# A change to a kernel

A Trainium2 kernel in Tile. Each change is traced through the code before it is run; then its result is given, and at the end why.

## The inputs

From the reference program:

~~~python
kernel_name = 'mk_adj_preln_d4_adj_512_17d222'
~~~

The reference program's inputs, by name, type and shape:

~~~text
x: float32 [128, 64, 512]
adj: float32 [128, 64, 64]
nodemask: float32 [128, 64]
L0_gnn_Wqk: float32 [512, 1024]
L0_gnn_Wv: float32 [512, 512]
L1_gnn_Wq_w: float32 [512, 512]
L1_gnn_Wq_b: float32 [512]
L1_gnn_Wk_w: float32 [512, 512]
L1_gnn_Wk_b: float32 [512]
L1_gnn_Wv_w: float32 [512, 512]
L1_gnn_Wv_b: float32 [512]
L2_gnn_Wq: float32 [512, 512]
L2_gnn_bq: float32 [512]
L2_gnn_Wk: float32 [512, 512]
L2_gnn_bk: float32 [512]
L2_gnn_Wv: float32 [512, 512]
L2_gnn_bv: float32 [512]
L2_gnn_Wo: float32 [512, 512]
L2_gnn_bo: float32 [512]
L3_gnn_Wv: float32 [512, 512]
L3_gnn_bv: float32 [512]
L3_gnn_aw: float32 [1024, 1]
L3_gnn_ab: float32 [1]
L3_gnn_Wk: float32 [3, 512, 512]
L3_gnn_bk: float32 [3, 512]
~~~

## The kernel

This version passes the check below. Parts that the changes do not touch are left out, as marked.

~~~python
from contextlib import ExitStack
import concourse.bass as bass
import concourse.tile as tile
from concourse import mybir
from concourse.masks import make_identity
from concourse._compat import with_exitstack
FP = mybir.dt.float32
AF = mybir.ActivationFunctionType
ALU = mybir.AluOpType
AX = mybir.AxisListType
P = 128
N = 64
D = 512
K = D // P
H = 8
TT = 2
T = TT * P
F = D // 2
EPS = 1e-5
@with_exitstack
def kernel_body(ctx: ExitStack, tc: tile.TileContext, a: dict, out: bass.AP):
    nc = tc.nc
    x_d, adj_d, adjT_d = a["x"], a["adj"], a["adjT"]
    n_tok = x_d.shape[0]
    n_blk = n_tok // T
    const = ctx.enter_context(tc.tile_pool(name="const", bufs=1))
    wpool = ctx.enter_context(tc.tile_pool(name="weights", bufs=1))
    big = ctx.enter_context(tc.tile_pool(name="big", bufs=2))
    med = ctx.enter_context(tc.tile_pool(name="med", bufs=3))
    snap = ctx.enter_context(tc.tile_pool(name="snap", bufs=2))
    small = ctx.enter_context(tc.tile_pool(name="small", bufs=3))
    ps_tr = ctx.enter_context(tc.tile_pool(name="ps_tr", bufs=2, space=bass.MemoryType.PSUM))
    ps_mm = ctx.enter_context(tc.tile_pool(name="ps_mm", bufs=4, space=bass.MemoryType.PSUM))
    ps_sc = ctx.enter_context(tc.tile_pool(name="ps_sc", bufs=2, space=bass.MemoryType.PSUM))
    def tokens(ap):
        return ap.rearrange("(t p) d -> p t d", p=P)
    def rows(b: int):
        return slice(b * T, (b + 1) * T)
    def load_x(b: int, source, stage: int):
        x = big.tile([P, TT, D], FP, tag="x", name=f"x{stage}_{b}", bufs=5)
        nc.sync.dma_start(x, tokens(source))
        return x
    def load_adjT(b: int, stage: int):
        adjT = med.tile([P, TT, N], FP, tag="adjT", name=f"adjT{stage}_{b}")
        nc.sync.dma_start(adjT, tokens(adjT_d[rows(b), :]))
        return adjT
    def load_adjq(b: int):
        adjq = med.tile([P, TT, 2, N], FP, tag="adjq", name=f"adjq_{b}")
        aq = adj_d[rows(b), :].rearrange("(t g q) j -> q t g j", g=2, q=N)
        for g in range(2):
            nc.sync.dma_start(adjq[g * N : (g + 1) * N], aq)
        return adjq
    B11, B21, B22, T1, T2, T4, T3 = range(7)
    quarters = ((B11, T3), (B21, B22))
    def slot(place: int, name: str):
        return wpool.tile([P, 7, 2, F], FP, tag=f"w{place}", name=name)
    sums_of_weights = ((T1, T3, B11), (T2, B22, T1), (T4, B21, T2), (T3, B22, T3))
    def formed(w, engine):
        for to, x, y in sums_of_weights:
            last = engine.tensor_tensor(w[:, to], w[:, x], w[:, y], ALU.subtract)
        return last
    chores = []
    def later(w):
        chores.extend((w, s) for s in sums_of_weights)
    def chore(n: int = 1):
        with tc.issue_after(behind[0].ins):
            for _ in range(min(n, len(chores))):
                w, (to, x, y) = chores.pop(0)
                nc.gpsimd.tensor_tensor(w[:, to], w[:, x], w[:, y], ALU.subtract)
    def fetched(name: str, place: int, queue):
        w = slot(place, name)
        for i in range(2):
            for j in range(2):
                queue.dma_start(
                    w[:, quarters[i][j]],
                    a[name][i * F : (i + 1) * F, j * F : (j + 1) * F].rearrange(
                        "(k p) o -> p k o", p=P
                    ),
                )
        return w
    def weight(name: str, place: int, queue):
        w = fetched(name, place, queue)
        formed(w, nc.gpsimd)
        return w
    def column(name: str):
        c = const.tile([P, K], FP, tag=name, name=name)
        nc.sync.dma_start(c, a[name])
        return c
    def row(name: str):
        r = const.tile([P, D], FP, tag=name, name=name)
        nc.sync.dma_start(r, a[name].to_broadcast([P, D]))
        return r
    def factor(ap, which: str, layer: int, queue):
        w = slot({"q": 4, "k": 5}[which], f"{which}_{layer}").rearrange("p s k o -> p (s k o)")
        w = [w[:, k * D : (k + 1) * D] for k in range(7)]
        for k in range(K):
            queue.dma_start(w[k], ap[k * P : (k + 1) * P, :])
        return w
    f0 = [
        factor(a["L0_Wqk"][:, i * D : (i + 1) * D], c, 0, queue)
        for i, (c, queue) in enumerate((("q", nc.scalar), ("k", nc.sync)))
    ]
    first = load_x(0, x_d[rows(0), :], 0), load_adjT(0, 0)
    mcol = const.tile([P, n_tok // P], FP, tag="mcol", name="mcol")
# ... lines 105 to 108 left out
    ident = const.tile([P, P], FP, tag="ident", name="ident")
    make_identity(nc, ident)
    ones_bd = const.tile([P, P], FP, tag="ones_bd", name="ones_bd")
    nc.gpsimd.memset(ones_bd, 0.0)
    eye = const.tile([P, N], FP, tag="eye", name="eye")
    for g in range(2):
        h = slice(g * N, (g + 1) * N)
        nc.vector.memset(ones_bd[h, h], 1.0)
        nc.vector.tensor_copy(eye[h, :], ident[h, h])
    neghalf = const.tile([P, TT], FP, tag="neghalf", name="neghalf")
    nc.gpsimd.memset(neghalf, -0.5)
    behind_norm = {}
    def norm(x, name: str):
        stats = small.tile([P, TT, 6], FP, tag="stats", name=f"stats_{name}")
        mv = small.tile([P, TT, 2], FP, tag="mv", name=f"mv_{name}")
# ... lines 124 to 126 left out
        ve = small.tile([P, TT], FP, tag="ve", name=f"ve_{name}")
        nc.vector.tensor_scalar(ve, mv[:, :, 1], EPS, None, ALU.add)
        rstd = small.tile([P, TT], FP, tag="rstd", name=f"rstd_{name}")
        by_rows = nc.gpsimd.tensor_tensor(rstd, ve, neghalf, ALU.pow)
        nmr = small.tile([P, TT], FP, tag="nmr", name=f"nmr_{name}")
# ... lines 132 to 134 left out
        behind_norm.setdefault(0, (by_rows, scaled))
        hs = []
        for t in range(TT):
            h = med.tile([P, D], FP, tag="h", name=f"h_{name}_{t}", bufs=6)
            hs.append(h)
            nc.scalar.activation(
                h, x[:, t, :], AF.Relu, bias=nmr[:, t : t + 1], scale=rstd[:, t : t + 1]
            )
        return hs
    def transposed(hs, name: str):
        hT = big.tile([P, K, T], FP, tag="hT", name=f"hT_{name}")
        for t, h in enumerate(hs):
            pt = ps_tr.tile([P, K, P], FP, tag="tr", name=f"tr_{name}_{t}")
            for k in range(K):
                nc.tensor.transpose(pt[:, k, :], h[:, k * P : (k + 1) * P], ident)
            ht = hT[:, :, t * P : (t + 1) * P]
            if t % 2:
                nc.scalar.copy(ht, pt)
            else:
                nc.vector.tensor_copy(ht, pt)
        return hT
    def norm_T(x, name: str):
        hs = norm(x, name)
        return hs, transposed(hs, name)
    kept_ab, kept_p = [None], [None]
    behind = [None]
    def sums(hT, name: str, places=("S", "S")):
        A11, A12, A21, A22 = (
            hT[:, j * 2 : (j + 1) * 2, i * P : (i + 1) * P] for i in range(2) for j in range(2)
        )
        (S1, S2), (S3, S4) = (
            (s[:, 0], s[:, 1])
            for s in (
                med.tile([P, 2, 2, P], FP, tag=tag, name=f"S{i}_{name}", bufs=6 if tag == "S" else 3)
                for i, tag in enumerate(places)
            )
        )
        nc.gpsimd.tensor_tensor(S1, A21, A22, ALU.add)
        nc.gpsimd.tensor_tensor(S2, S1, A11, ALU.subtract)
        nc.gpsimd.tensor_tensor(S4, A12, S2, ALU.subtract)
        behind[0] = nc.gpsimd.tensor_tensor(S3, A11, A21, ALU.subtract)
        return {1: (A11, B11), 4: (A22, T4), 5: (S1, T1), 6: (S2, T2),
                2: (A12, B21), 3: (S4, B22), 7: (S3, T3)}
    class Product:
        def __init__(self, name: str, feature_major: bool = False):
            self.name, self.feature_major = name, feature_major
            ab = ps_mm.tile([P, 2, F], FP, tag="mm", name=f"ab_{name}")
            dc = ps_mm.tile([P, 2, F], FP, tag="mm", name=f"dc_{name}")
            self.a, self.b, self.d, self.c = ab[:, 0], ab[:, 1], dc[:, 0], dc[:, 1]
            self.begun = set()
        def add(self, which: int, ops, w, last: bool = True):
# ... lines 186 to 190 left out
            for k in range(2):
                if self.feature_major:
                    for m in range(2):
                        nc.tensor.matmul(
                            dst[:, m * P : (m + 1) * P],
                            w[:, place, k, m * P : (m + 1) * P], left[:, k, :],
                            start=key not in self.begun, stop=last and k == 1, skip_group_check=True,
                        )
                        self.begun.add(key)
                else:
                    nc.tensor.matmul(
                        dst, left[:, k, :], w[:, place, k, :],
                        start=key not in self.begun, stop=last and k == 1, skip_group_check=True,
                    )
                    self.begun.add(key)
        def early(self, ops, w, which, last: bool = True):
            for i in which:
                self.add(i, ops, w, last)
        def temp(self, tag):
            return snap.tile([P, F], FP, tag=tag, name=f"{tag}_{self.name}")
        def first(self, ops, w, beside: bool = False):
            self.early(ops, w, (5, 1) if beside else (1, 6))
            if not beside:
                self.keep_ab()
        def second(self, ops, w, bias=None, beside: bool = False):
            self.early(ops, w, (6, 4) if beside else (5, 4))
            if beside:
                self.keep_ab()
            self.keep_dc(bias)
        def keep_ab(self):
            self.p1, self.u2 = self.temp("p1"), self.temp("u2")
            kept_p[0] = nc.scalar.copy(self.p1, self.a)
            self.kept = nc.vector.tensor_tensor(self.u2, self.b, self.p1, ALU.add)
            kept_ab[0] = self.kept
        def keep_dc(self, bias=None):
            self.p5, self.u3 = self.temp("p5"), self.temp("u3")
            if bias is None:
                nc.scalar.copy(self.p5, self.c)
            else:
                for m in range(2):
                    f = slice(m * P, (m + 1) * P)
                    nc.scalar.activation(
                        self.p5[:, f], self.c[:, f], AF.Identity, bias=bias[:, 2 + m : 3 + m]
                    )
        def late(self, ops, w, last: bool = True):
            for i in (2, 7, 3):
                self.add(i, ops, w, last)
        def store(self, y):
            nc.scalar.copy(y[:, 0, :F], self.a)
            nc.vector.tensor_tensor(self.u3, self.b, self.p1, ALU.add)
            nc.vector.tensor_tensor(y[:, 1, :F], self.d, self.u3, ALU.add)
            nc.vector.tensor_tensor(y[:, 0, F:], self.c, self.u2, ALU.add)
            nc.gpsimd.tensor_tensor(y[:, 1, F:], self.u3, self.p5, ALU.add)
# ... lines 244 to 266 left out
        def add_to(self, x):
            nc.gpsimd.tensor_tensor(x[:, 0, F:], self.u2, x[:, 0, F:], ALU.add)
            nc.gpsimd.tensor_tensor(x[:, 1, F:], self.p5, x[:, 1, F:], ALU.add)
            nc.vector.tensor_tensor(self.u3, self.b, self.p1, ALU.add)
            nc.vector.tensor_tensor(x[:, 0, :F], self.a, x[:, 0, :F], ALU.add)
            nc.vector.tensor_tensor(x[:, 1, :F], self.d, x[:, 1, :F], ALU.add)
            self.taken = nc.vector.tensor_tensor(x[:, 0, F:], self.c, x[:, 0, F:], ALU.add)
            nc.gpsimd.tensor_tensor(x[:, 1, F:], self.u3, x[:, 1, F:], ALU.add)
            behind[0] = nc.gpsimd.tensor_tensor(
                x[:, 1, :F], self.u3, x[:, 1, :F], ALU.add
            )
    def side_by_side(*parts, between=()):
        between = iter(between)
        made = []
        for ops, w, bias, store, name in parts:
            p = Product(name, bias is not None)
            p.first(ops, w, len(parts) > 1)
            if not made:
                for act in next(between, ()):
                    act()
            p.second(ops, w, bias, len(parts) > 1)
            made.append(p)
        for p, (ops, w, bias, store, name) in zip(made, parts):
            for act in next(between, ()):
                act()
            p.late(ops, w)
            store(p)
        for acts in between:
            for act in acts:
                act()
        return made
    def products(uT, vT, name: str):
        ps = ps_sc.tile([P, TT, N], FP, tag="sc", name=f"sc_{name}")
        for t in range(TT):
            for k in range(K):
                for g in range(2):
                    c = slice(t * P + g * N, t * P + (g + 1) * N)
                    nc.tensor.matmul(
                        ps[g * N : (g + 1) * N, t, :], uT[:, k, c], vT[:, k, c],
                        start=(k == 0), stop=(k == K - 1), skip_group_check=True,
                    )
        return ps
    half = [slice(g * N, (g + 1) * N) for g in range(2)]
    def neighbour_sums(ps, e, us):
        for t in range(TT):
            for g in range(2):
                nc.tensor.matmul(
                    ps[t][half[g ^ t]], e[half[g], t, :], us[t][half[g]], start=True, stop=True
                )
        return [(0, slice(0, P), slice(0, P))] + [(1, half[g], half[1 - g]) for g in range(2)]
    def graph_sums(e, cols: int, name: str):
        ps = ps_sc.tile([P, cols], FP, tag="sc", name=f"sm_{name}")
        nc.tensor.matmul(ps, ones_bd, e, start=True, stop=True)
        return ps
    def reciprocals(e, name: str):
        den = graph_sums(e.rearrange("p t i -> p (t i)"), TT * N, name)
        r = small.tile([P, TT, N], FP, tag="r", name=f"r_{name}", bufs=2)
        nc.vector.reciprocal(r.rearrange("p t i -> p (t i)"), den)
        return r
    def transpose_weights(*pairs):
        pts = [
            [
                pool.tile([P, K, P], FP, tag=tag, name=f"tw_{name}_{m}")
                for m, (pool, tag) in enumerate(places)
            ]
            for w, name, places, on_scalar, to in pairs
        ]
        for k in range(K):
            for (w, *_), mine in zip(pairs, pts):
                for m, pt in enumerate(mine):
                    nc.tensor.transpose(pt[:, k, :], w[k][:, m * P : (m + 1) * P], ident)
        last = [None, None]
        for m in range(K):
            for (_, _, _, on_scalar, to), mine in zip(pairs, pts):
                flat = mine[m].rearrange("p k i -> p (k i)")
                if m in on_scalar:
                    last[1] = nc.scalar.copy(to[m], flat)
                else:
                    last[0] = nc.vector.tensor_copy(to[m], flat)
        return last
    in_mm = ((ps_mm, "mm"),) * K
    elsewhere = ((ps_tr, "tr"), (ps_sc, "sc")) * 2
    def folded(aT, bT, layer: int, m, amid=lambda: None):
        for i in range(K):
            pm = ps_mm.tile([P, D], FP, tag="mm", name=f"pf_{layer}_{i}")
# ... lines 352 to 357 left out
            nc.vector.tensor_copy(m[:, quarters[i // 2][1], i % 2, :], pm[:, F:])
            if i == 1 - layer:
                with tc.issue_after(last.ins):
                    amid()
        return m
    def setup0():
        m = folded(*f0, 0, slot(0, "fold0"), lambda: turned(0))
        last = formed(m, nc.vector)
        msc = const.tile([P, n_tok // P], FP, tag="msc", name="msc")
        with tc.issue_after(behind_norm[0][1].ins):
            nc.vector.tensor_scalar(msc, mcol, -(float(D) ** -0.5), None, ALU.mult)
        return m, msc, last
    def setup1():
        qT, kT = (factor(a[f"L1_W{c}"], c, 1, nc.sync) for c in "qk")
        bias = big.tile([P, 2, P, K], FP, tag="v", name="b1qk")
        for i, n in enumerate(("L1_bq", "L1_bk")):
            nc.sync.dma_start(
                bias[:, i], a[n].rearrange("(o p) k -> o p k", o=1).to_broadcast([P, P, K])
            )
        w1v = fetched("L1_Wv", 3, nc.sync)
        yield
        rows = [med.tile([P, K, P], FP, tag="pT", name=f"b1_{i}", bufs=3) for i in range(2)]
        for i, r in enumerate(rows):
            nc.scalar.copy(r.rearrange("o k p -> o p k"), bias[:, i])
        rows = [r.rearrange("o k p -> o (k p)") for r in rows]
        yield
        u = const.tile([P, K], FP, tag="u1", name="u1")
        cc = small.tile([P, K], FP, tag="cc", name="c1", bufs=1)
        d = const.tile([P, 1], FP, tag="d1", name="d1")
        c1 = const.tile([P, 2, D + 1], FP, tag="u3", name="c1")[:, 0, :D]
        m = slot(2, "fold1")
        qt, kt = (
            f[K:] + [m[:, spare].rearrange("p k o -> p (k o)")]
            for f, spare in ((qT, T1), (kT, T2))
        )
        transpose_weights((qT, "q1", in_mm, range(K), qt))
        taken = transpose_weights((kT, "k1", elsewhere, (1, 3), kt))
        folded(kt, qt, 1, m, lambda: layer0_end(0, *softmax))
        formed(m, nc.gpsimd)
        with tc.issue_after(behind[0].ins):
            formed(w1v, nc.gpsimd)
        def dots(*sums):
            for to, x, by in sums:
                junk = med.tile([P, D], FP, tag="e2", name="bias1", bufs=3)
                nc.vector.scalar_tensor_tensor(
                    junk, x, 1.0, rows[by], ALU.mult, ALU.mult, accum_out=to
                )
        with tc.issue_after(taken[0].ins):
            dots((d, rows[0], 1))
            dots(*((u[:, k : k + 1], qT[k], 1) for k in range(K)))
            dots(*((cc[:, k : k + 1], kT[k], 0) for k in range(K)))
        crow = tc.dram_tile([1, D], FP, name="c1_row")
        nc.sync.dma_start(crow.rearrange("o (k p) -> p (o k)", p=P), cc)
        nc.sync.dma_start(c1, crow.to_broadcast([P, D]))
        w2 = [fetched(f"L2_W{c}", 4 + i, nc.sync) for i, c in enumerate("qk")]
        for w in w2:
            later(w)
        yield m, u, c1, d, w1v, w2
    def layer0(b: int, x, adjT, hs, hT, between, before):
        ops = sums(hT, f"0_{b}")
        gv = big.tile([P, 2, TT, D], FP, tag="qk", name=f"gv_{b}")
        am = small.tile([P, TT, N], FP, tag="am", name=f"am_{b}", bufs=2)
        with tc.issue_after(behind_norm[0][0].ins):
            nc.gpsimd.tensor_tensor(
                am,
                adjT,
                mcol[:, b * TT : (b + 1) * TT].unsqueeze(2).to_broadcast([P, TT, N]),
                ALU.mult,
            )
        before()
        pa = [
            pool.tile([P, D], FP, tag=tag, name=f"pa_{b}_{t}")
            for t, (pool, tag) in enumerate((
                ((ps_sc, "sc"), (ps_sc if b % 2 else ps_mm, "sc" if b % 2 else "mm"))
                if b else ((ps_tr, "tr"),) * 2
            ))
        ]
        aggs = [
            med.tile([P, D], FP, tag="agg", name=f"agg_{b}_{t}", bufs=2) for t in range(TT)
        ]
        for t, to, at in neighbour_sums(pa, am, hs):
            nc.scalar.copy(aggs[t][to], pa[t][at])
        parts = [
            (ops, m0, None, lambda p: p.store(gv[:, 0]), f"g0_{b}"),
            (ops, w0v, None, lambda p: p.store(gv[:, 1]), f"v0_{b}"),
        ]
        side_by_side(*parts[:: 1 if b else -1], between=between)
        w = small.tile([P, TT], FP, tag="w", name=f"w_{b}")
        for t in range(TT):
            nc.vector.scalar_tensor_tensor(
                aggs[t], gv[:, 0, t, :], msc[:, b * TT + t : b * TT + t + 1], aggs[t],
                ALU.mult, ALU.mult, accum_out=w[:, t : t + 1],
            )
        wd = small.tile([P, TT, N], FP, tag="e", name=f"wd_{b}")
        nc.vector.tensor_tensor(
            wd,
            eye.unsqueeze(1).to_broadcast([P, TT, N]),
            w.unsqueeze(2).to_broadcast([P, TT, N]),
            ALU.mult,
        )
        return x, gv, w, wd
    def layer0_end(b: int, x, gv, w, wd):
        wrow = graph_sums(wd.rearrange("p t i -> p (t i)"), TT * N, f"w_{b}")
        mn = small.tile([P, TT], FP, tag="mx0", name=f"mn0_{b}")
        nc.vector.tensor_reduce(
            mn, wrow.rearrange("p (t i) -> p t i", t=TT), AX.X, ALU.min
        )
        nc.vector.tensor_tensor(w, w, mn, ALU.subtract)
        tot = small.tile([P, TT], FP, tag="tot", name=f"tot_{b}")
        for t in range(TT):
            nc.scalar.activation(
                wd[:, t, :], wrow[:, t * N : (t + 1) * N], AF.Exp, bias=mn[:, t : t + 1],
                scale=-1.0, accum_out=tot[:, t : t + 1],
            )
        ex = small.tile([P, TT], FP, tag="ex", name=f"ex_{b}")
        nc.scalar.activation(ex, w, AF.Exp, scale=-1.0)
        att = small.tile([P, TT], FP, tag="att", name=f"att_{b}")
        nc.vector.reciprocal(att, tot)
        nc.vector.tensor_tensor(att, att, ex, ALU.mult)
        for t in range(TT):
            nc.vector.scalar_tensor_tensor(
                x[:, t, :], gv[:, 1, t, :], att[:, t : t + 1], x[:, t, :], ALU.mult, ALU.add
            )
    def layer1(b: int, x, adjT, hs, hT, between, before):
        m1, u1, c1, d1, w1v = made1[:5]
        ops = sums(hT, f"1_{b}")
        gT = big.tile([P, K, T], FP, tag="qk", name=f"gT_{b}")
        v = big.tile([P, TT, D], FP, tag="v", name=f"v1_{b}")
        _, of_v = side_by_side(
            (ops, m1, u1, lambda p: p.store_T(gT, u1), f"g1_{b}"),
            (ops, w1v, None, lambda p: p.store(v), f"v1_{b}"),
            between=between,
        )
        be = small.tile([P, TT], FP, tag="be", name=f"be_{b}")
        for t in range(TT):
            hc = med.tile([P, D], FP, tag="agg", name=f"hc_{b}_{t}", bufs=2)
            with tc.issue_after(of_v.kept.ins):
                nc.vector.scalar_tensor_tensor(
                    hc, hs[t], 1.0, c1, ALU.mult, ALU.mult, accum_out=be[:, t : t + 1]
                )
        nc.vector.tensor_scalar(be, be, d1, None, ALU.add)
        before()
        s = products(gT, hT, f"1_{b}")
        e = small.tile([P, TT, N], FP, tag="e", name=f"e1_{b}")
        for t in range(TT):
            nc.scalar.activation(e[:, t, :], s[:, t, :], AF.Exp, bias=be[:, t : t + 1])
        nc.vector.tensor_tensor(e, e, adjT, ALU.mult)
        return of_v, v, e
    def layer1_end(b: int, x, v, e, to):
        po = [ps_tr.tile([P, D], FP, tag="tr", name=f"po1_{b}_{t}") for t in range(TT)]
        pool, tag = (ps_mm, "mm") if b + 1 < n_blk else (ps_sc, "sc")
        den = [pool.tile([P, 1], FP, tag=tag, name=f"den1_{b}_{t}") for t in range(TT)]
        for t in range(TT):
            for g in range(2):
                nc.tensor.matmul(
                    den[t][half[g ^ t]], e[half[g], t, :], ones_bd[half[g], g * N : g * N + 1],
                    start=True, stop=True,
                )
        parts = neighbour_sums(po, e, [v[:, t, :] for t in range(TT)])
        r = small.tile([P, TT], FP, tag="r1", name=f"r1_{b}")
        for t in range(TT):
            nc.vector.reciprocal(r[:, t : t + 1], den[t])
        for t, out_at, at in parts:
            nc.vector.scalar_tensor_tensor(
                x[out_at, t, :], po[t][at], r[at, t : t + 1], x[out_at, t, :], ALU.mult, ALU.add
            )
        nc.sync.dma_start(tokens(to), x)
    hq = H // 2
    def setup2():
        bvc = const.tile([P, K], FP, tag="b2v", name="b2v")
        nc.sync.dma_start(bvc, a["L2_bv"].rearrange("o (k p) -> p (o k)", p=P))
        made = bvc, row("L2_bo"), fetched("L2_Wv", 0, nc.sync), fetched("L2_Wo", 1, nc.sync)
        for w in made[2:]:
            later(w)
        return made
    of_qk = {}
    def layer2_in(b: int, hT, between=()):
        with tc.issue_after((of_qk[b - 1][1].stored if b else behind[0]).ins):
            ops = sums(hT, f"2_{b}")
        qk = big.tile([P, 2, K, T], FP, tag="qk", name=f"qk_{b}")
        of_qk[b] = side_by_side(*(
            (ops, w, bias, lambda p, i=i, bias=bias: p.store_T(qk[:, i], bias), f"{'qk'[i]}2_{b}")
            for i, (w, bias) in enumerate(zip(made1[5], (b2q, b2k)))
        ), between=between)
        return qk, ops
    def values(b: int, ops):
        p = Product(f"v2_{b}")
        p.first(ops, made2[2])
        p.second(ops, made2[2])
        yield
        p.late(ops, made2[2])
        v = big.tile([P, TT, D], FP, tag="v", name=f"v2_{b}")
        p.store(v)
        yield v
    def layer2_scores(b: int, adjq, qk):
        ss = [
            ps_sc.tile([P, TT, hq // 2, 2, N], FP, tag="sc", name=f"s2_{b}_{o}") for o in range(2)
        ]
        for t in range(TT):
            for c in range(hq):
                for g in range(2):
                    tok = slice(t * P + g * N, t * P + (g + 1) * N)
                    for par in range(2):
                        f = slice(par * N, (par + 1) * N)
                        half = par ^ (c % 2)
                        nc.tensor.matmul(
                            ss[c % 2][half * N : (half + 1) * N, t, c // 2, g, :],
                            qk[f, 0, c, tok], qk[f, 1, c, tok],
                            start=True, stop=True,
                        )
        es = []
        for o in range(2):
            e = med.tile([P, TT, hq // 2, 2, N], FP, tag="e2", name=f"e2_{b}_{o}", bufs=3)
# ... lines 571 to 579 left out
            mx = small.tile([P, TT * hq], FP, tag="mx2", name=f"mx2_{b}_{o}")
# ... lines 581 to 584 left out
            nc.scalar.activation(e, e, AF.Exp, scale=0.25)
            es.append(e)
        return es
    def layer2_divided(b: int, es):
        for o, e in enumerate(es):
            eh = e.rearrange("p t c g j -> p (t c g) j")
            r = small.tile([P, TT * hq], FP, tag="r2", name=f"r2_{b}_{o}")
            nc.vector.tensor_reduce(r, eh, AX.X, ALU.add)
            nc.vector.reciprocal(r, r)
            nc.gpsimd.tensor_tensor(
                eh, eh, r.unsqueeze(2).to_broadcast([P, TT * hq, N]), ALU.mult
            )
    def layer2_turned(b: int, es):
        pTs = []
        for o, e in enumerate(es):
            pt = ps_tr.tile([P, TT, hq // 2, P], FP, tag="tr", name=f"tr2_{b}_{o}")
# ... lines 601 to 605 left out
            pT = med.tile([P, TT, hq // 2, P], FP, tag="pT", name=f"pT_{b}_{o}", bufs=3)
            nc.scalar.copy(pT, pt)
            pTs.append(pT)
        return pTs
    def layer2_context(b: int, v, pTs):
        pcs = [
            ps_tr.tile([P, hq, TT, N], FP, tag="tr", name=f"pc_{b}_{g}") for g in range(2)
# ... lines 613 to 626 left out
        cT = big.tile([P, K, T], FP, tag="hT", name=f"cT_{b}")
# ... lines 628 to 638 left out
    def out_part(b: int, x, cT):
        return sums(cT, f"c_{b}"), made2[3], None, lambda p: p.add_to(x), f"o2_{b}"
    def setup3():
        aw = const.tile([P, K, 2], FP, tag="aw", name="aw")
        nc.sync.dma_start(aw, a["L3_aw"])
        bv = const.tile([P, K], FP, tag="bv3", name="bv3")
        nc.sync.dma_start(bv, a["L3_bv"])
        ab = const.tile([P, 1], FP, tag="ab", name="ab")
        nc.sync.dma_start(ab, a["L3_ab"].to_broadcast([P, 1]))
        pair = big.tile([P, 2, D], FP, tag="v", name="w3vT")
        chunks = [pair[:, k, :] for k in range(2)] + [
            med.tile([P, D], FP, tag="agg", name=f"w3vT_{k}", bufs=2) for k in range(2, K)
        ]
        for k, w in enumerate(chunks):
            nc.sync.dma_start(w, a["L3_WvT"][k * P : (k + 1) * P, :])
        pu = ps_sc.tile([2, D], FP, tag="sc", name="pu3")
        pc = ps_sc.tile([2, 1], FP, tag="sc", name="pc3")
        for k in range(K):
            for to, x in ((pu, chunks[k]), (pc, bv[:, k : k + 1])):
                nc.tensor.matmul(to, aw[:, k, :], x, start=(k == 0), stop=(k == K - 1))
        us2 = med.tile([2, D], FP, tag="h", name="us2", bufs=6)
        cs2 = small.tile([2, 1], FP, tag="cc", name="cs2", bufs=1)
# ... lines 661 to 665 left out
        uc = const.tile([P, 2, D + 1], FP, tag="u3", name="u3")
# ... lines 667 to 670 left out
        c3 = const.tile([P, 1], FP, tag="c3", name="c3")
        nc.vector.tensor_tensor(c3, uc[:, 0, D:], uc[:, 1, D:], ALU.add)
        nc.vector.tensor_tensor(c3, c3, ab, ALU.add)
        bs = const.tile([P, D], FP, tag="bs", name="bs")
        nc.sync.dma_start(bs, a["L3_bk"][0:1, :].to_broadcast([P, D]))
        for i in range(1, 3):
            bi = med.tile([P, D], FP, tag="agg", name=f"bk{i}", bufs=2)
# ... lines 678 to 682 left out
    def fetch3(b: int):
        if b < n_blk:
            loaded3[b] = load_x(b, x2[b], 3), load_adjT(b, 3)
    def layer3_norm(b: int):
        x, adjT = loaded3.pop(b)
        return x, adjT, norm(x, f"3_{b}")
    def layer3_dots(b: int, x, adjT, hs):
        us, c3, _ = made3
        sij = small.tile([P, 2, TT], FP, tag="sij", name=f"sij_{b}")
        for s in range(2):
            for t in range(TT):
                hu = med.tile([P, D], FP, tag="agg", name=f"hu_{b}_{s}_{t}", bufs=2)
                nc.vector.scalar_tensor_tensor(
                    hu, hs[t], 1.0, us[s], ALU.mult, ALU.mult,
                    accum_out=sij[:, s, t : t + 1],
                )
        di = small.tile([P, TT, N], FP, tag="e", name=f"di_{b}")
# ... lines 700 to 705 left out
        sj = small.tile([P, TT], FP, tag="sj", name=f"sj_{b}")
        nc.vector.tensor_scalar(sj, sij[:, 0, :], c3, None, ALU.add)
        return x, adjT, hs, di, sj
    def layer3_in(b: int, x, adjT, hs, e, sj, made: list):
        pi = graph_sums(e.rearrange("p t i -> p (t i)"), TT * N, f"i_{b}")
# ... lines 711 to 718 left out
        al = small.tile([P, TT, N], FP, tag="am", name=f"al_{b}", bufs=2)
        nc.vector.tensor_tensor(al, e, adjT, ALU.mult)
        yield
        made.append((x, al, sums(transposed(hs, f"3_{b}"), f"3_{b}")))
        yield
    def layer3_head(b: int, ops, between):
        y = big.tile([P, 2, TT, D], FP, tag="qk", name=f"y12_{b}")
        side_by_side(*(
            (ops, w3[i], None, lambda p, i=i: p.store(y[:, i - 1]), f"y{i}_{b}") for i in (2, 1)
        ), between=between)
        return y
    def layer3_tail(b: int, al, ops, y):
        p = Product(f"y0_{b}")
        last = b + 1 == n_blk
        p.first(ops, w3[0])
        if not last:
            p.second(ops, w3[0])
        yield
        den = [ps_tr.tile([P, 1], FP, tag="tr", name=f"den3_{b}_{t}") for t in range(TT)]
        for t in range(TT):
            for g in range(2):
                nc.tensor.matmul(
                    den[t][half[g ^ t]], al[half[g], t, :], ones_bd[half[g], g * N : g * N + 1],
                    start=True, stop=True,
                )
        po = [ps_sc.tile([P, D], FP, tag="sc", name=f"po2_{b}_{t}") for t in range(TT)]
        parts = neighbour_sums(po, al, [y[:, 1, t, :] for t in range(TT)])
        r = small.tile([P, TT], FP, tag="r1", name=f"r3_{b}")
        for t in range(TT):
            nc.vector.tensor_scalar(r[:, t : t + 1], den[t], 1e-12, None, ALU.add)
        nc.vector.reciprocal(r, r)
        for t, to, at in parts:
            nc.vector.scalar_tensor_tensor(
                y[to, 0, t, :], po[t][at], r[at, t : t + 1], y[to, 0, t, :], ALU.mult, ALU.add
            )
        bs = made3[2]
        y0 = big.tile([P, TT, D], FP, tag="v", name=f"y0_{b}")
        if last:
            p.second(ops, w3[0])
        else:
            nc.gpsimd.tensor_tensor(p.u2, p.u2, bs[:, F:], ALU.add)
        nc.gpsimd.tensor_tensor(p.p5, p.p5, bs[:, F:], ALU.add)
# ... lines 761 to 779 left out
    def layer3_end(b: int, x, al, y, r, y0):
        po = [ps_sc.tile([P, D], FP, tag="sc", name=f"po3_{b}_{t}") for t in range(TT)]
        tz = [med.tile([P, D], FP, tag="pT", name=f"tz_{b}_{t}", bufs=3) for t in range(TT)]
        for t, out_at, at in neighbour_sums(po, al, [y[:, 0, t, :] for t in range(TT)]):
            nc.scalar.activation(tz[t][out_at], po[t][at], AF.Copy, scale=r[at, t : t + 1])
        for t in range(TT):
            nc.gpsimd.tensor_tensor(tz[t], tz[t], y0[:, t, :], ALU.add)
            nc.vector.scalar_tensor_tensor(
                x[:, t, :], tz[t], 0.0, x[:, t, :], ALU.max, ALU.add
            )
        nc.sync.dma_start(tokens(out[rows(b), :]), x)
    def layer3_last(b: int, x, al, y, r, y0, ops, p):
        po = [ps_sc.tile([P, D], FP, tag="sc", name=f"po3_{b}_{t}") for t in range(TT)]
        tz = [med.tile([P, D], FP, tag="pT", name=f"tz_{b}_{t}", bufs=3) for t in range(TT)]
        to = tokens(out[rows(b), :])
        parts = neighbour_sums(po, al, [y[:, 0, t, :] for t in range(TT)])
        p.add(2, ops, w3[0])
# ... lines 797 to 800 left out
        for t, out_at, at in parts[1:]:
# ... lines 802 to 805 left out
        for t in range(TT):
            nc.vector.scalar_tensor_tensor(
                x[:, t, :], tz[t], 0.0, x[:, t, :], ALU.max, ALU.add
            )
            nc.sync.dma_start(to[:, t], x[:, t])
    x1 = [tc.dram_tile([T, D], FP, name=f"x1_{b}") for b in range(n_blk)]
    x2 = [tc.dram_tile([T, D], FP, name=f"x2_{b}") for b in range(n_blk)]
    steps = [(layer, b0 + i) for b0 in range(0, n_blk, 2) for layer in (0, 1) for i in (0, 1)]
    loaded = {0: first}
    normed = {}
    def prepare(i: int):
        layer, b = steps[i]
        if b not in loaded:
            loaded[b] = load_x(b, x_d[rows(b), :], 0), load_adjT(b, 0)
        normed[i] = norm(loaded[b][0], f"{layer}_{b}")
    def second():
        with tc.issue_after(of_m0.ins):
            prepare(1)
    def further():
        with tc.issue_after(kept_ab[0].ins), tc.issue_after(kept_p[0].ins):
            next(setup)
    def turned(i: int):
        layer, b = steps[i]
        normed[i] = normed[i], transposed(normed[i], f"{layer}_{b}")
    loaded2, normed2 = {}, {}
    def fetch2(b: int):
        if b < n_blk:
            loaded2[b] = load_x(b, x1[b], 2), load_adjq(b)
    def prepare2(b: int):
        if b < n_blk:
            for t in range(TT):
                x = loaded2[b][0]
                nc.vector.tensor_tensor(x[:, t, :], x[:, t, :], b1v, ALU.add)
            normed2[b] = norm(x, f"2_{b}")
    def first2(b: int, of_v):
        with tc.issue_after(of_v.kept.ins):
            prepare2(b)
    def turned2(b: int):
        if b < n_blk:
            normed2[b] = transposed(normed2[b], f"2_{b}")
    taken = transpose_weights(
        (f0[0], "q0", in_mm, (2, 3), f0[0]),
        (f0[1], "k0", ((ps_sc, "sc"), (ps_tr, "tr")) * 2, (0, 1), f0[1]),
    )
    with tc.issue_after(taken[0].ins), tc.issue_after(taken[1].ins):
        prepare(0)
    m0, msc, of_m0 = setup0()
    with tc.issue_after(behind_norm[0][1].ins):
        formed(w0v, nc.vector)
    loaded[1] = load_x(1, x_d[rows(1), :], 0), load_adjT(1, 0)
    setup = setup1()
    next(setup)
    begun = []
    def nothing():
        pass
    open_end = nothing
    for i, (layer, b) in enumerate(steps):
        if i == len(steps) - 2:
            fetch2(0)
        between = [[], [chore], []]
        if i == 0:
            between[1].append(further)
        if i == 1:
            begun = []
            made1 = next(setup)
        for n, end in begun:
            between[n].append(end)
        begun = []
        if i + 1 < len(steps):
            between[0].append(lambda: prepare(i + 1) if i else second())
            between[2].append(lambda: turned(i + 1))
        else:
            fetch2(1)
            between[0].append(lambda: first2(0, of_v))
            between[2].append(lambda: turned2(0))
        if layer == 0:
            softmax = layer0(b, *loaded[b], *normed[i], between, open_end if b % 2 else nothing)
            begun = [(0, lambda b=b, softmax=softmax: layer0_end(b, *softmax))]
        else:
            of_v, *attention = layer1(
                b, *loaded[b], *normed[i], between, open_end if b % 2 else nothing
            )
            def open_end(b=b, a=attention):
                layer1_end(b, loaded[b][0], *a, x1[b])
                if b == n_blk - 2:
                    fetch2(2)
        if i == len(steps) - 3:
            made2 = setup2()
    w3, made_in = {}, []
    made3 = normed3 = None
    ending = [lambda: None]
    def layer3_step(b: int, ahead: bool = True):
        nonlocal normed3
        x, al, ops = made_in.pop(0)
        stages = layer3_in(b + 1, *normed3, made_in) if b + 1 < n_blk else iter(())
        def begin():
            nonlocal normed3
            if b + 2 < n_blk and ahead:
                with tc.issue_after(kept_ab[0].ins):
                    normed3 = layer3_norm(b + 2)
        y = layer3_head(b, ops, [
            [begin], [ending.pop()], [lambda: next(stages, None), lambda: next(stages, None)]
        ])
        yield
        tail = layer3_tail(b, al, ops, y)
        for _ in range(2):
            next(tail)
            yield
        r, y0, kept = next(tail)
        ending.append(lambda: layer3_end(b, x, al, y, r, y0))
        if b + 1 == n_blk:
            ending[0] = lambda: layer3_last(b, x, al, y, r, y0, ops, kept)
        if b + 2 < n_blk:
            with tc.issue_after(kept.ins):
                if ahead:
                    normed3 = layer3_dots(b + 2, *normed3)
                    fetch3(b + 3)
                else:
                    fetch3(b + 2)
                    normed3 = layer3_norm(b + 2)
        yield
    qk, ops = layer2_in(0, normed2[0], [
        [lambda: first2(1, of_v), chore], [open_end, chore], [lambda: turned2(1)]
    ])
    coming = values(0, ops)
    next(coming)
    es = layer2_scores(0, loaded2[0][1], qk)
    layer2_divided(0, es)
    v = next(coming)
    behind[0] = of_qk[0][1].stored
    chore(2)
    for i in (2, 1):
        w3[i] = fetched(f"L3_Wk{i}", 1 + i, nc.sync)
        later(w3[i])
    for b in range(n_blk):
        x = loaded2[b][0]
        with tc.issue_after(behind[0].ins):
            for t in range(TT):
                nc.gpsimd.tensor_tensor(x[:, t, :], x[:, t, :], made2[1], ALU.add)
        stages = iter(())
        if b == n_blk - 2:
            stages = layer3_in(0, *normed3, made_in)
        if b + 1 < n_blk:
            qk, ops = layer2_in(b + 1, normed2[b + 1], [
                [], [lambda: chore(1 if b else 2), lambda: next(stages, None)]
            ])
        else:
            parts = layer3_step(0, False)
            next(parts)
            chore(2)
        if b == n_blk - 2:
            w3[0] = fetched("L3_Wk0", 4, nc.sync)
            later(w3[0])
        pTs = layer2_turned(b, es)
        if b + 1 < n_blk:
            with tc.issue_after(of_qk[b + 1][1].taken.ins):
                prepare2(b + 2)
            fetch2(b + 3)
            coming = values(b + 1, ops)
            next(coming)
        else:
            next(parts)
        cT = layer2_context(b, v, pTs)
        part = out_part(b, x, cT)
        if b + 1 < n_blk:
            es = layer2_scores(b + 1, loaded2[b + 1][1], qk)
            v = next(coming)
            turned2(b + 2)
            next(stages, None)
        else:
            next(parts)
            next(parts)
        (of_o,) = side_by_side(part)
        if b + 1 < n_blk:
            with tc.issue_after(of_o.kept.ins):
                layer2_divided(b + 1, es)
        chore(2 if b == n_blk - 2 else 0)
        nc.sync.dma_start(tokens(x2[b]), x)
        if b == n_blk - 4:
            made3 = setup3()
        if n_blk - 3 <= b < n_blk - 1:
            fetch3(b - n_blk + 3)
            normed3 = layer3_norm(b - n_blk + 3)
            with tc.issue_after(of_o.taken.ins):
                normed3 = layer3_dots(b - n_blk + 3, *normed3)
        elif b == n_blk - 1:
            with tc.issue_after(of_o.taken.ins):
                normed3 = layer3_dots(2, *normed3)
            fetch3(3)
    for b in range(1, n_blk):
        for _ in layer3_step(b):
            pass
    ending.pop()()
def _laid_out(i):
    def column(b):
        return b.reshape(K, P).T
    x = i["x"]
    g, n, d = x.shape
    return {
        "x": x.reshape(g * n, d),
        "adj": i["adj"].reshape(g * n, n),
        "adjT": i["adj"].transpose(0, 2, 1).reshape(g * n, n),
        "nodemask": i["nodemask"],
        "maskcol": i["nodemask"].reshape(g * n // P, P).T,
# ... lines 1010 to 1034 left out
def kernel(**inputs):
# ... lines 1036 to 1042 left out
    for name, v in _laid_out({k: _np.asarray(v) for k, v in inputs.items()}).items():
        v = _np.ascontiguousarray(v)
        arrays[f"in_{name}_dram"] = v
        args[name] = nc.dram_tensor(
# ... lines 1047 to 1049 left out
    out = nc.dram_tensor("out_0_dram", (shape[0] * shape[1], shape[2]), FP, kind="ExternalOutput").ap()
# ... lines 1051 to 1055 left out
~~~

## The check

Each version is built for the chip and then run in the instruction-level simulator with its race detector on. The run must end, and the outputs must be finite and agree with the reference within bounds. A version can fail by a data race, a semaphore race, a deadlock, NaN or inf, wrong values, a read of memory that it has not written, or a refusal by the build. The simulator fills memory that was never written with NaN and refuses most reads of bytes that still belong to an earlier tile. Tile gives a tile its slot at its first write; tiles of one tag take their slots in the order in which the code first writes them, while other ready work may be reordered; a deadlock over slots is found when the kernel is built. The race detector takes semaphore waits and drains, with what follows from them, as order. Queue order serves between TensorE's matmuls and transposes, except in the row-tile case below; on another engine it does not order a compute instruction's write after an earlier compute instruction's read, whatever the distance. It also counts as data races, when nothing orders them, two engines on one PSUM bank and 32-partition quadrant, reads included; two matmuls from different row tiles of one tiling mode into one bank and quadrant; and two Pool instructions in which different Q7 cores both read or both write the same 16 partitions, the cores being counted from each operand's start partition. A wait on an engine's compute instruction covers its earlier compute instructions. Most reads of SBUF or PSUM bytes last written under another tensor's name are refused, padding included.

## Change 1, to the kernel above

~~~diff
--- before.py
+++ after.py
@@ -295,8 +295,7 @@
             for act in acts:
                 act()
         return made
-    def products(uT, vT, name: str):
-        ps = ps_sc.tile([P, TT, N], FP, tag="sc", name=f"sc_{name}")
+    def products(uT, vT, ps):
         for t in range(TT):
             for k in range(K):
                 for g in range(2):
@@ -413,9 +412,7 @@
         for w in w2:
             later(w)
         yield m, u, c1, d, w1v, w2
-    def layer0(b: int, x, adjT, hs, hT, between, before):
-        ops = sums(hT, f"0_{b}")
-        gv = big.tile([P, 2, TT, D], FP, tag="qk", name=f"gv_{b}")
+    def layer0_sums(b: int, adjT, hs, pools):
         am = small.tile([P, TT, N], FP, tag="am", name=f"am_{b}", bufs=2)
         with tc.issue_after(behind_norm[0][0].ins):
             nc.gpsimd.tensor_tensor(
@@ -424,19 +421,23 @@
                 mcol[:, b * TT : (b + 1) * TT].unsqueeze(2).to_broadcast([P, TT, N]),
                 ALU.mult,
             )
-        before()
+        tags = {ps_tr: "tr", ps_mm: "mm", ps_sc: "sc"}
         pa = [
-            pool.tile([P, D], FP, tag=tag, name=f"pa_{b}_{t}")
-            for t, (pool, tag) in enumerate((
-                ((ps_sc, "sc"), (ps_sc if b % 2 else ps_mm, "sc" if b % 2 else "mm"))
-                if b else ((ps_tr, "tr"),) * 2
-            ))
+            pool.tile([P, D], FP, tag=tags[pool], name=f"pa_{b}_{t}")
+            for t, pool in enumerate(pools)
         ]
+        tag, bufs = ("pT", 3) if b % 2 else ("agg", 2)
         aggs = [
-            med.tile([P, D], FP, tag="agg", name=f"agg_{b}_{t}", bufs=2) for t in range(TT)
+            med.tile([P, D], FP, tag=tag, name=f"agg_{b}_{t}", bufs=bufs) for t in range(TT)
         ]
         for t, to, at in neighbour_sums(pa, am, hs):
             nc.scalar.copy(aggs[t][to], pa[t][at])
+        return aggs
+    def layer0(b: int, x, adjT, hs, hT, aggs, between):
+        ops = sums(hT, f"0_{b}")
+        gv = big.tile([P, 2, TT, D], FP, tag="qk", name=f"gv_{b}")
+        if aggs is None:
+            aggs = layer0_sums(b, adjT, hs, (ps_sc if b else ps_tr,) * 2)
         parts = [
             (ops, m0, None, lambda p: p.store(gv[:, 0]), f"g0_{b}"),
             (ops, w0v, None, lambda p: p.store(gv[:, 1]), f"v0_{b}"),
@@ -496,17 +497,21 @@
                     hc, hs[t], 1.0, c1, ALU.mult, ALU.mult, accum_out=be[:, t : t + 1]
                 )
         nc.vector.tensor_scalar(be, be, d1, None, ALU.add)
-        before()
-        s = products(gT, hT, f"1_{b}")
+        ps = ps_sc.tile([P, TT * N + 1], FP, tag="sc", name=f"sc_{b}")
+        for act in before:
+            act(ps[:, TT * N :])
+        s = products(gT, hT, ps[:, : TT * N].rearrange("p (t n) -> p t n", t=TT))
         e = small.tile([P, TT, N], FP, tag="e", name=f"e1_{b}")
         for t in range(TT):
             nc.scalar.activation(e[:, t, :], s[:, t, :], AF.Exp, bias=be[:, t : t + 1])
         nc.vector.tensor_tensor(e, e, adjT, ALU.mult)
         return of_v, v, e
-    def layer1_end(b: int, x, v, e, to):
+    def layer1_end(b: int, x, v, e, to, den=None):
         po = [ps_tr.tile([P, D], FP, tag="tr", name=f"po1_{b}_{t}") for t in range(TT)]
+        if den is None:
+            den = ps_sc.tile([P, 1], FP, tag="sc", name=f"den1_{b}_0")
         pool, tag = (ps_mm, "mm") if b + 1 < n_blk else (ps_sc, "sc")
-        den = [pool.tile([P, 1], FP, tag=tag, name=f"den1_{b}_{t}") for t in range(TT)]
+        den = den, pool.tile([P, 1], FP, tag=tag, name=f"den1_{b}_1")
         for t in range(TT):
             for g in range(2):
                 nc.tensor.matmul(
@@ -856,9 +861,9 @@
     setup = setup1()
     next(setup)
     begun = []
-    def nothing():
-        pass
-    open_end = nothing
+    ends, aggs = {}, {}
+    def summed(b: int, hs, pools):
+        aggs[b] = layer0_sums(b, loaded[b][1], hs, pools)
     for i, (layer, b) in enumerate(steps):
         if i == len(steps) - 2:
             fetch2(0)
@@ -872,23 +877,31 @@
             between[n].append(end)
         begun = []
         if i + 1 < len(steps):
-            between[0].append(lambda: prepare(i + 1) if i else second())
+            if i + 1 not in normed:
+                between[0].append(lambda: prepare(i + 1) if i else second())
+            if layer and b % 2:
+                between[1].append(lambda: prepare(i + 2))
             between[2].append(lambda: turned(i + 1))
         else:
             fetch2(1)
             between[0].append(lambda: first2(0, of_v))
             between[2].append(lambda: turned2(0))
         if layer == 0:
-            softmax = layer0(b, *loaded[b], *normed[i], between, open_end if b % 2 else nothing)
+            softmax = layer0(b, *loaded[b], *normed[i], aggs.pop(b, None), between)
             begun = [(0, lambda b=b, softmax=softmax: layer0_end(b, *softmax))]
         else:
-            of_v, *attention = layer1(
-                b, *loaded[b], *normed[i], between, open_end if b % 2 else nothing
-            )
-            def open_end(b=b, a=attention):
-                layer1_end(b, loaded[b][0], *a, x1[b])
+            before = []
+            if b % 2 and i + 2 < len(steps):
+                before.append(lambda _: summed(b + 1, normed[i + 1][0], (ps_sc, ps_mm)))
+                before.append(lambda _: summed(b + 2, normed[i + 2], (ps_mm, ps_mm)))
+            if b:
+                before.append(ends.pop(b - 1))
+            of_v, *attention = layer1(b, *loaded[b], *normed[i], between, before)
+            def ended(den=None, b=b, a=attention):
+                layer1_end(b, loaded[b][0], *a, x1[b], den)
                 if b == n_blk - 2:
                     fetch2(2)
+            ends[b] = ended
         if i == len(steps) - 3:
             made2 = setup2()
     w3, made_in = {}, []
@@ -925,7 +938,7 @@
                     normed3 = layer3_norm(b + 2)
         yield
     qk, ops = layer2_in(0, normed2[0], [
-        [lambda: first2(1, of_v), chore], [open_end, chore], [lambda: turned2(1)]
+        [lambda: first2(1, of_v), chore], [ends[n_blk - 1], chore], [lambda: turned2(1)]
     ])
     coming = values(0, ops)
     next(coming)
~~~

### Trace

1. Hunks in order.
- `products` takes its PSUM view from the caller and no longer allocates an "sc" tile.
- `layer0_sums` is split from `layer0`: `am` (tag "am", bufs 2), `pa` in caller-chosen pools.
- `aggs` use tag "pT" (bufs 3) for odd b and "agg" (bufs 2) for even b; `layer0` makes them itself only when `aggs is None`.
- `layer1`: one "sc" tile `ps` [P, 129]; column 128 goes to each act in `before`, columns 0..127 to `products`.
- `layer1_end`: `den[0]` is passed in or is a fresh "sc" tile; `den[1]` as before.
- `ends`, `aggs`, `summed` replace `nothing` and `open_end`.
- Loop: an odd layer-1 step also runs `prepare(i + 2)`, two `summed` calls and `ends.pop(b - 1)`; an even one with b > 0 runs `ends.pop(b - 1)`.
- `layer2_in(0, …)` calls `ends[n_blk - 1]`.

2. Python bookkeeping. `steps` is (0,0),(0,1),(1,0),(1,1),(0,2),(0,3),(1,2),(1,3),… The value of n_blk is not printed; `b == n_blk - 4` and `steps` require an even value of at least 4.
- i=3: `between[0]` prepares 4, `between[1]` prepares 5, `between[2]` turns 4. Then `normed[4][0]` is the hs list and `normed[5]` is still the plain hs list, matching the two `summed` calls.
- i=4: `5 in normed`, so no second prepare; `turned(5)` runs.
- `ends`: i=2 has b=0 and pops nothing; i=3 pops 0; i=6 pops 1; i=7 pops 2. On the last step `i + 2 < len(steps)` is false and the else branch skips `prepare(i + 2)`. `ends[n_blk - 1]` is called with `den=None`.
The names resolve.

3. Tag "x", bufs 5. `ended(1)` now runs in step 6. At i=3, x0, x1, x2, x3 are live and x0 is stored in `before`. At i=7: x2, x3, x4, x5 (x1 stored in step 6). For the last pair with n_blk=4: `fetch2(0)` at i=6 reads x1[0], written at i=3. `fetch2(1)` at i=7 reads x1[1], written by `ends.pop(1)` in step 6, earlier in the code. Live at the start of step 7: x2, x3, x2_0, x2_1; `fetch2(2)` follows the store of x2. Five slots suffice.

4. Tag "adjT", bufs 3. At i=3 adjT1, adjT2, adjT3 are live; adjT0's last read was `e, e, adjT` in step 2. At i=7: adjT3, 4, 5, with adjT2 finished in step 6. Exactly three each time.

5. Tag "h", bufs 6. In step 3: hs of (1,1), (0,2), (0,3), two each, six. `prepare(5)` needs the slots of hs (1,0), last read by `hc` in step 2, which waits on nothing later. Step 4 makes no h; step 5 makes two after `summed` freed four. No cycle.

6. Tag "agg", bufs 2. Step 3 writes hc_1_0, hc_1_1, then agg_2_0, agg_2_1, read at the end of step 4. Step 5's aggs sit in "pT". The next "agg" writers are `hc` in step 6, after those reads. `setup3`'s chunks come in layer 2. No third tile competes while agg_2 is held.

7. Tag "pT", bufs 3. In step 0, `further` writes b1_0 and b1_1. Their last readers, `dots`, are traced in `made1 = next(setup)` at i=1, before `layer0(1)`. agg_1_0 takes the third slot; agg_1_1 waits for a `rows` release. Can `dots` depend on agg_1_1? They read `rows`, `qT[k]`, `kT[k]` and follow `taken[0]` on VectorE, all earlier in the code. ScalarE's copy merely stalls. [P,K,P] and [P,D] are both 2 KiB per partition, so the tag does not grow. agg_3 (written in step 3, read in step 5) holds two of three slots with no other user until layer 2.

8. Tags "v" (2), "e" (3), "am" (2). v1_0 and v1_1 are live in step 3, v1_0 freed by `ended(0)`. Step 6 writes v1_2 while v1_1 is held; `ended(1)` frees it later in step 6, before v1_3. b1qk was freed in step 0. For "e": e1_1 is held to step 6; wd_2 (step 4) ends in step 5; wd_3 ends in `between[0]` of step 6; e1_2 follows `ended(1)`. At most three. am_2 and am_3 take both slots and are consumed at once.

9. Tag "sc", bufs 2, step 3. Slots come at first write: pa_2_0 first, then `ps` at the den matmul. pa_2_0 is released by its ScalarE copy. In step 6, `wrow` of `layer0_end(3)` is read before `ps` is written. For `ends[n_blk - 1]`: den_0 and den_1 take both "sc" slots; `ps` of the last step was released after its Exp reads, and its den column's reciprocal belongs to the previous end. No cycle.

10. Tag "mm", bufs 4, step 3. After `side_by_side` all four ab/dc tiles are released by the stores. pa_2_1, pa_3_0, pa_3_1, den1_0_1 take four slots. In step 6 only den1_1_1 follows the stores. Enough.

11. Row tiles in `neighbour_sums`. For t=0, g=0 writes partitions 0-63 from rows 0-63, and g=1 writes 64-127 from rows 64-127: different quadrants. t=1 swaps halves but in another tile, hence another bank, also for the pair (ps_mm, ps_mm), since all are live together.

12. The shared bank `ps`, 129 fp32 = 516 B, one bank. The den matmuls write `den[0][half[g]]` from row tile g: contraction over 64 rows, 64 output partitions. `products` writes `ps[g*N:(g+1)*N, t, :]` with 128 contraction rows. Same bank and quadrants. Is this two row tiles of one tiling mode? The den matmul at g=1 uses a 64-row tile at row 64; `products` uses the full 128 rows, a different tiling mode, so the detector's rule as stated does not cover the pair. Further, `nc.vector.reciprocal(r[:, t : t + 1], den[t])` reads the bank between them in code order; Tile serializes two engines on one bank within a tensor, so `products` waits for the reciprocal, which waits for the den matmuls. That chain orders the two matmul groups too.

13. Written-bits in `ps`. The Trainium skill, "PSUM — Partial Sum Buffer", states that a first matmul clears bits, not data, over the bank and its quadrants. The den matmuls use `start=True, stop=True`, finish before `products`, and are already read. Each `products` group starts at k=0 on its own quadrants; t=1's start follows t=0's completed group. Column 128 is written on all 128 partitions before the reciprocal. In step 2 (b=0) column 128 is neither written nor read; the Exp reads only `s[:, t, :]`.

14. ScalarE's Exp on `s` against VectorE's reciprocal: Exp waits on `products`, which waits on the reciprocal. Ordered. Operands stay legal: fp32, no GpSimd PSUM access, output offsets 4-byte aligned.

15. `add`, `folded` and `norm` are partly left out, `store_T` wholly.

16. Every tag count closes, several with no spare slot ("h", "adjT", "mm"), which leaves a slot deadlock as the lesser risk. The riskiest new access is `products` writing the bank that holds den; the reciprocal's read of `den[t]`, placed before `s = products(...)`, closes it. The forecast is a pass.

Verdict before the run: it passes the check (chance of passing: 70 in 100).

### Result

The version passed the check.

## Why change 1 passed

A near version failed with a data race:

~~~text
PsumBankConflict: PSUM bank conflict (core 0): PE WRITE(sc_1_983) and the earlier PE WRITE(sc_1_983) both use PSUM bank 7, partitions 64-95, and nothing orders them: the earlier instruction is PE instruction #312 and engine PE is only synchronized with PE instructions through #300. PSUM collision: two Tensor Engine matmuls from different row tiles (stationary operands at SBUF partitions 64 and 0, tiling mode 64x64) write the same PSUM bank quadrant (partitions 64-127 and 64-127) without ordering. The PE array runs different row tiles of one tiling mode concurrently; on trn2 this is NRT error 1004 (PSUM_COLLISION) at 4 or more fp32 columns per matmul and silently wrong sums at 1-2 columns.
[cut]
~~~

From that version to this one:

~~~diff
--- before.py
+++ after.py
@@ -498,5 +498,5 @@
                 )
         nc.vector.tensor_scalar(be, be, d1, None, ALU.add)
-        ps = ps_sc.tile([P, TT * N + TT], FP, tag="sc", name=f"sc_{b}")
+        ps = ps_sc.tile([P, TT * N + 1], FP, tag="sc", name=f"sc_{b}")
         for act in before:
             act(ps[:, TT * N :])
@@ -508,11 +508,13 @@
         return of_v, v, e
     def layer1_end(b: int, x, v, e, to, den=None):
+        po = [ps_tr.tile([P, D], FP, tag="tr", name=f"po1_{b}_{t}") for t in range(TT)]
         if den is None:
-            den = ps_sc.tile([P, TT], FP, tag="sc", name=f"den1_{b}")
-        po = [ps_tr.tile([P, D], FP, tag="tr", name=f"po1_{b}_{t}") for t in range(TT)]
+            den = ps_sc.tile([P, 1], FP, tag="sc", name=f"den1_{b}_0")
+        pool, tag = (ps_mm, "mm") if b + 1 < n_blk else (ps_sc, "sc")
+        den = den, pool.tile([P, 1], FP, tag=tag, name=f"den1_{b}_1")
         for t in range(TT):
             for g in range(2):
                 nc.tensor.matmul(
-                    den[half[g ^ t], t : t + 1], e[half[g], t, :], ones_bd[half[g], g * N : g * N + 1],
+                    den[t][half[g ^ t]], e[half[g], t, :], ones_bd[half[g], g * N : g * N + 1],
                     start=True, stop=True,
                 )
@@ -520,5 +522,5 @@
         r = small.tile([P, TT], FP, tag="r1", name=f"r1_{b}")
         for t in range(TT):
-            nc.vector.reciprocal(r[:, t : t + 1], den[:, t : t + 1])
+            nc.vector.reciprocal(r[:, t : t + 1], den[t])
         for t, out_at, at in parts:
             nc.vector.scalar_tensor_tensor(
~~~

The weak place is the denominator matmuls of `layer1_end`, now that `den[0]` shares the scores' tile `ps`. Each takes `e[half[g], t, :]` as its stationary operand, so g picks the row tile, and writes `half[g ^ t]`. For t=0, g=1 the operand starts at partition 64 and the output is 64-127; the next matmul, t=1, g=0, starts at partition 0 and also writes 64-127.

The Trainium skill, "PSUM — Partial Sum Buffer", states that writes from different row tiles of one tiling mode into one bank and quadrant collide, and the message agrees with it.

The near version allocated `[P, TT * N + TT]` and wrote `den[half[g ^ t], t : t + 1]`, so both columns lay in one bank. Its message names that pair: two PE writes to `sc_1_983`, operands at partitions 64 and 0, mode 64x64, outputs 64-127. At one column the message predicts silently wrong sums on trn2 (not run).

This version lends only t=0 the spare column, `[P, TT * N + 1]`, and `den = den, pool.tile([P, 1], ...)` gives t=1 its own live tile and so its own bank, as the two `den` tiles of the original kernel did. Within `den[0]` the two row tiles write different quadrants. `products` contracts over 128 rows, another tiling mode, which the check's rule leaves to queue order.

The trace in hindsight. Steps 11 and 12 came nearest: they applied the row-tile rule to `neighbour_sums` and to `den[0]` against `products`. The pair that broke the near version, `den` at t=0 against t=1, was never tested; step 10 only counted den1_0_1 as an "mm" slot, and step 16 ranked `products` as the riskiest access.

Step 5, "after `summed` freed four", is false: `summed` is the last reader of two tiles, the hs of (0,2); those of (0,3) are last read by `turned(5)` at i=4.

Step 7, "no other user until layer 2", rests on the unprinted n_blk: from 6 upward agg_5 uses "pT" at i=7. The result settles step 16's doubt about a slot deadlock.

To carry over. When a change packs small matmul outputs into a shared PSUM tile, list each matmul's stationary start partition and output partitions. Two of one tiling mode from different row tiles onto the same quadrant need separate banks, or a wait or an explicit drain between them.
